# A change to a kernel

A Trainium2 kernel in raw Bass for eight cores. Each change is traced through the code before it is run; then its result is given, and at the end why.

## The inputs

From the reference program:

~~~python
kernel_name = 'mk_adj_preln_d4_adj_r2_ff6ac5'
~~~

The reference program's inputs, by name, type and shape, before any split over the cores:

~~~text
x: float32 [8, 1024, 128]
adj: int32 [1024, 1024]
L0_gnn_Wq: float32 [128, 128]
L0_gnn_bq: float32 [128]
L0_gnn_Wk: float32 [128, 128]
L0_gnn_bk: float32 [128]
L0_gnn_Wv: float32 [128, 128]
L0_gnn_bv: float32 [128]
L0_gnn_Wo: float32 [128, 128]
L0_gnn_bo: float32 [128]
L0_gnn_gamma: float32 [128]
L0_gnn_beta: float32 [128]
L1_gnn_W: float32 [128, 128]
L1_gnn_a: float32 [256, 1]
L2_gnn_W: float32 [128, 128]
L2_gnn_a: float32 [256, 1]
L3_gnn_mlp1_w: float32 [128, 256]
L3_gnn_mlp1_b: float32 [256]
L3_gnn_mlp2_w: float32 [256, 128]
L3_gnn_mlp2_b: float32 [128]
L3_gnn_W_fc: float32 [256, 256]
L3_gnn_a_fc: float32 [512, 1]
L3_gnn_W_hand: float32 [128, 128]
L3_gnn_a_hand: float32 [256, 1]
~~~

## The kernel

This version passes the check below. Parts that the changes do not touch are left out, as marked.

~~~python
import math
from contextlib import ExitStack
import concourse.bass as bass
from concourse import mybir
F32 = mybir.dt.float32
F32R = mybir.dt.float32r
BF16 = mybir.dt.bfloat16
I32 = mybir.dt.int32
ALU = mybir.AluOpType
ACT = mybir.ActivationFunctionType
AX_X = mybir.AxisListType.X
P = 128
N = 1024
F = 128
NT = N // P
PAIRS = NT // 2
PW = 2 * P
HEADS = 4
D = F // HEADS
HALF = 512
HALF_TILES = HALF // P
QC = 4
PIECES = ((0, HALF, 8, 0), (HALF, PW, 4, 8), (HALF + PW, PW, 4, 12))
# ... lines 24 to 29 stand in the diff
AHEAD = 2
WT_RING = 3
CONSTS = 7
NBIAS_AT = 12
# ... lines 34 to 36 left out
W2 = 2 * F
GATS = 3
# ... lines 39 to 45 left out
LOWEST_WEIGHT = math.exp(-2.0 * CLIP)
SCORE_SCALE = 1.0 / math.sqrt(D)
S1, MINUS_S1, STEEP_S1 = F, F + 1, F + 2
FE = F + 3
def layout(widths):
    at, out = 0, {}
# ... lines 52 to 55 left out
FIRST, FIRST_W = layout([("wq", F), ("wk", F), ("wv", F), ("bv", F), ("bq", 1), ("bk", 1)])
LATER, LATER_W = layout(
# ... lines 58 to 66 left out
    def sem(self, name):
        self.sems += 1
        return self.nc.alloc_semaphore(name)
class Norm:
# ... lines 71 to 86 left out
    def vector_stats(self, dve, t):
        dve.wait_ge(self.x_ready, t + 1)
        dve.bn_stats(self.stats[:, t, :], self.x[:, t, :]).then_inc(self.stats_made, 1)
    def vector_mean(self, dve, t):
        dve.wait_ge(self.stats_made, t + 1)
        dve.bn_aggr(self.mv[:, t, :], self.stats[:, t, :]).then_inc(self.mv_made, 1)
    def vector_eps(self, dve, t0, t1):
        dve.wait_ge(self.mv_made, t1)
        dve.tensor_scalar(self.var_eps[:, t0:t1], self.mv[:, t0:t1, 1], LN_EPS, None,
                          ALU.add).then_inc(self.eps_added, t1 - t0)
# ... lines 97 to 106 left out
    def vector_scale(self, dve, t):
        dve.wait_ge(self.rstd_made, t + 1)
        dve.tensor_scalar(self.y[:, t, :], self.x[:, t, :], self.mv[:, t, 0:1], self.rstd[:, t:t + 1],
                          ALU.subtract, ALU.mult).then_inc(self.y_made, 1)
# ... lines 111 to 123 left out
class ZNorm(Norm):
# ... lines 125 to 127 left out
    def vector_stats(self, dve, t):
        self.att.wait_z(dve, t)
        dve.bn_stats(self.stats[:, t, :], self.att.z(t)).then_inc(self.stats_made, 1)
class Gat:
    def __init__(self, c, tag, k, kind, x, x_in, x_out, norm, ps, w, nbias, shared, hT=None, hT_made=None):
        self.k, self.kind, self.x, self.x_in, self.x_out, self.norm = k, kind, x, x_in, x_out, norm
        self.w, self.nbias, self.m = w, nbias, shared
        self.turned, self.acc, self.prep, self.preps, self.own = ps
        self.hT = hT if hT is not None else c.sb(f"{tag}_hT", [P, N])
# ... lines 137 to 143 left out
        self.rden = c.sb(f"{tag}_rden", [P, NT])
        self.s2_done = c.sem(f"{tag}_s2_done")
# ... lines 146 to 151 left out
        self.t_made = c.sem(f"{tag}_t_made")
# ... lines 153 to 156 left out
        self.rden_made = c.sem(f"{tag}_rden_made")
        if kind != "hand":
            self.yT_done = c.sem(f"{tag}_yT_done")
        self.out_made = c.sem(f"{tag}_out_made")
        if kind == "elu":
            self.rest_made = c.sem(f"{tag}_rest_made")
        if kind == "hand":
            self.ev_made = c.sem(f"{tag}_ev_made")
            self.cut_made = c.sem(f"{tag}_cut_made")
            self.exp2_made = c.sem(f"{tag}_exp2_made")
            self.rest_made = c.sem(f"{tag}_rest_made")
            self.sum_made = c.sem(f"{tag}_sum_made")
    def shares(self, p):
        return self.preps <= p < self.own
    def tensor_turn(self, pe, p):
        self.norm.wait_y(pe, 2 * p + 2)
        if self.shares(p):
            pe.wait_ge(self.s2_made, p - self.preps + 1)
        for q in range(2):
            last = pe.transpose(self.prep(p)[0][:, q * P:(q + 1) * P], self.norm.y[:, 2 * p + q, :], self.w["ident"])
        last.then_inc(self.yT_done, 1)
    def scalar_hT(self, act, p):
        act.wait_ge(self.yT_done, p + 1)
        act.activation(self.hT[:, p * PW:(p + 1) * PW], self.prep(p)[0][:, 0:PW], ACT.Relu).then_inc(self.hT_made, 1)
    def tensor_s2(self, pe, p):
        pe.wait_ge(self.hT_made, p + 1)
        if self.shares(p):
# ... lines 184 to 189 stand in the diff
        if self.kind == "hand" and p < self.own:
            pe.wait_ge(self.s2_made, p + 1)
        for q in range(2):
            t = 2 * p + q
            last = pe.matmul(self.prep(p)[1][:, q * FE:(q + 1) * FE], self.hT[:, t * P:(t + 1) * P],
                             self.w["later"][:, LATER[f"W{self.k}"]], start=True, stop=True)
        last.then_inc(self.H_done, 1)
    def tensor_products(self, pe, p):
        self.tensor_s2(pe, p)
        self.tensor_H(pe, p)
    def scalar_s2(self, act, p):
        act.wait_ge(self.s2_done, p + 1)
        act.activation(self.s2row[:, p * PW:(p + 1) * PW], self.prep(p)[0][:, 0:PW], ACT.Copy).then_inc(self.s2_made, 1)
    def scalar_H(self, act, p):
        act.wait_ge(self.H_done, p + 1)
        act.activation(self.H[:, 2 * p:2 * p + 2, :], self.prep(p)[1][:, 0:2 * FE].rearrange("p (t f) -> p t f", t=2),
                       ACT.Copy).then_inc(self.H_made, 1)
    def scalar_products(self, act, p):
        self.scalar_s2(act, p)
        self.scalar_H(act, p)
    def vector_max(self, dve, t):
        if t == 0:
            dve.wait_ge(self.s2_made, PAIRS)
            dve.wait_ge(self.w["nbias_made"], NT)
        if t >= 2:
            dve.wait_ge(self.t_made, t - 1)
        dve.tensor_tensor_reduce(self.m["y"][:, t % 2, :], self.s2row[:], self.nbias[:, t, :], 0.25, LOWEST,
                                 ALU.subtract, ALU.max, self.u[:, t:t + 1]).then_inc(self.y_max, 1)
    def vector_shift(self, dve, t):
        dve.wait_ge(self.y_max, t + 1)
        dve.wait_ge(self.H_made, t // 2 + 1)
        one = slice(t, t + 1)
        dve.scalar_tensor_tensor(out=self.below[:, one], in0=self.u[:, one], scalar=-4.0 * SLOPE,
                                 in1=self.H[:, t, STEEP_S1:STEEP_S1 + 1], op0=ALU.mult,
                                 op1=ALU.add).then_inc(self.below_made, 1)
    def vector_scores(self, dve, t):
        one = slice(t, t + 1)
        if t >= 2:
            dve.wait_ge(self.pr_made, t - 1)
        dve.scalar_tensor_tensor(out=self.m["t"][:, t % 2, :], in0=self.s2row[:],
                                 scalar=self.H[:, t, MINUS_S1:MINUS_S1 + 1], in1=self.m["y"][:, t % 2, :],
                                 op0=ALU.max, op1=ALU.add).then_inc(self.t_made, 1)
# ... lines 232 to 234 left out
    def vector_rden(self, dve, t):
        dve.wait_ge(self.pr_made, t + 1)
        dve.reciprocal(self.rden[:, t:t + 1], self.den[:, t:t + 1]).then_inc(self.rden_made, 1)
    def vector_finish(self, dve, t):
        m = self.m
        if self.kind == "plain":
            dve.wait_ge(self.weighed, t + 1)
            dve.wait_ge(self.rden_made, t + 1)
            dve.scalar_tensor_tensor(out=self.x[:, t, :], in0=self.acc(t), scalar=self.rden[:, t:t + 1],
                                     in1=self.x[:, t, :], op0=ALU.mult, op1=ALU.add).then_inc(self.x_out, 1)
        elif self.kind == "elu":
            dve.wait_ge(self.out_made, t + 1)
            dve.scalar_tensor_tensor(out=m["part"][:, t, :], in0=m["ev"][:, t, :], scalar=1.0, in1=m["rv"][:, t, :],
                                     op0=ALU.min, op1=ALU.add).then_inc(self.rest_made, 1)
# ... lines 249 to 283 stand in the diff
                self.vector_max(dve, t)
                self.vector_shift(dve, t)
                self.vector_scores(dve, t)
            if 1 <= t <= NT:
                self.vector_rden(dve, t - 1)
# ... lines 289 to 292 left out
    def vector_late(self, dve, norm):
# ... lines 294 to 299 left out
        for p in range(PAIRS):
            first, second = 2 * p, 2 * p + 1
            if p == 1:
                self.vector_rden(dve, NT - 1)
            self.vector_out(dve, first)
# ... lines 305 to 310 stand in the diff
                    norm.vector_scale(dve, t)
                self.vector_out(dve, second)
            self.vector_x(dve, second)
            norm.vector_statistics(dve, first, second + 1)
            if 0 < p < PAIRS - 1:
# ... lines 316 to 319 left out
    def vector_out(self, dve, t):
        if self.kind == "elu":
            m = self.m
            dve.wait_ge(self.out_made, t + 1)
            dve.scalar_tensor_tensor(out=m["part"][:, t, :], in0=m["ev"][:, t, :], scalar=1.0, in1=m["rv"][:, t, :],
                                     op0=ALU.min, op1=ALU.add).then_inc(self.rest_made, 1)
    def vector_x(self, dve, t):
        m = self.m
        if self.kind == "elu":
            dve.wait_ge(self.rest_made, t + 1)
            dve.scalar_tensor_tensor(out=self.x[:, t, :], in0=m["part"][:, t, :], scalar=-1.0, in1=self.x[:, t, :],
                                     op0=ALU.add, op1=ALU.add).then_inc(self.x_out, 1)
        else:
            dve.wait_ge(self.out_made, t + 1)
            dve.tensor_tensor(self.x[:, t, :], self.x[:, t, :], m["rv"][:, t, :], ALU.add).then_inc(self.x_out, 1)
    def scalar_exp(self, act, t):
        m = self.m
        act.wait_ge(self.t_made, t + 1)
# ... lines 338 to 347 left out
    def scalar_outs(self, act, t):
        act.wait_ge(self.weighed, t + 1)
        act.wait_ge(self.rden_made, t + 1)
        one = self.rden[:, t:t + 1]
        if self.kind == "plain":
            act.activation(self.m["rv"][:, t, :], self.acc(t), ACT.Copy, scale=one).then_inc(self.out_made, 1)
            return
        exp = act.activation(self.m["ev"][:, t, :], self.acc(t), ACT.Exp, scale=one)
# ... lines 356 to 365 stand in the diff
            if t >= 1:
                self.scalar_evacuate(act, t - 1)
# ... lines 368 to 380 stand in the diff
                self.scalar_exp(act, t)
            if 0 <= t - 1 < NT:
                self.scalar_evacuate(act, t - 1)
            if t < NT:
# ... lines 385 to 390 left out
    def tensor_turned(self, pe, t):
        pe.wait_ge(self.pr_made, t + 1)
        if t == 0:
            pe.wait_ge(self.H_made, PAIRS)
# ... lines 395 to 400 left out
    def tensor_warm(self, pe):
        pe.wait_ge(self.H_made, PAIRS)
        for made, count in ((self.y_max, 1), (self.t_made, 1)):
            pe.wait_ge(made, count)
# ... lines 405 to 410 left out
    def tensor_weigh(self, pe, t):
        pe.wait_ge(self.prT_made, t + 1)
        if t >= 2:
            pe.wait_ge(self.out_made, t - 1)
# ... lines 415 to 418 left out
    def tensor(self, pe, early, late):
        self.tensor_warm(pe)
        for t in range(NT + 7):
            if t < NT:
                self.tensor_turned(pe, t)
            if t == 0:
                self.tensor_fill(pe)
            early(t)
# ... lines 427 to 437 stand in the diff
        self.norm, self.w, self.x_in = norm, w, x_in
        self.yT_ps, self.f1_ps, self.cols_ps, self.o1_ps, self.H_ps, self.acc, self.gT_ps, self.m2_ps = ps
        self.hT = c.sb(f"{tag}_hT", [P, N])
        self.o1T = c.sb(f"{tag}_o1T", [P, 2, N])
        self.H = c.sb(f"{tag}_H", [P, NT, W2 + 3])
# ... lines 443 to 449 left out
        self.rden = c.sb(f"{tag}_rden", [P, NT])
        self.v, self.ev, self.g, self.g2T = shared
        self.o2T = c.sb(f"{tag}_o2T", [P, N])
        self.o2m1 = c.sb(f"{tag}_o2_less_1", [P, NT, F])
# ... lines 454 to 470 left out
        self.rden_made = c.sem(f"{tag}_rden_made")
        self.v_made = c.sem(f"{tag}_v_made")
        self.exp1_made = c.sem(f"{tag}_exp1_made")
        self.cut_made = c.sem(f"{tag}_cut_made")
        self.exp2_made = c.sem(f"{tag}_exp2_made")
        self.g_made = c.sem(f"{tag}_g_made")
        self.gT_done = c.sem(f"{tag}_gT_done")
        self.g2T_made = c.sem(f"{tag}_g2T_made")
        self.m2_done = c.sem(f"{tag}_m2_done")
# ... lines 480 to 485 stand in the diff
            pe.wait_ge(self.o1_made, 2)
        for q in range(2):
            last = pe.transpose(self.yT_ps(p)[:, q * P:(q + 1) * P], self.norm.y[:, 2 * p + q, :], self.w["ident"])
        last.then_inc(self.yT_done, 1)
    def scalar_hT(self, act, p):
        act.wait_ge(self.yT_done, p + 1)
        act.activation(self.hT[:, p * PW:(p + 1) * PW], self.yT_ps(p), ACT.Relu).then_inc(self.hT_made, 1)
# ... lines 493 to 499 left out
    def scalar_o1(self, act, p):
        act.wait_ge(self.o1_done, p + 1)
        b1 = self.w["later"][:, LATER["b1"]]
        for c in range(2):
            act.activation(self.o1T[:, c, p * PW:(p + 1) * PW], self.o1_ps(p)[:, c, :], ACT.Relu,
                           bias=b1[:, c:c + 1]).then_inc(self.o1_made, 1)
    def tensor_cols(self, pe):
        pe.wait_ge(self.x_in, NT - 1)
        pe.wait_ge(self.o1_made, 2 * PAIRS)
# ... lines 509 to 519 left out
    def tensor_H(self, pe, t):
        pe.wait_ge(self.o1_made, 2 * (t // 2) + 2)
        if t in H_AFTER:
            pe.wait_ge(self.H_made, H_AFTER[t])
        if t == 6:
            pe.wait_ge(self.cols_made, 1)
        if t == 7:
            pe.wait_ge(self.x_in, NT)
        at = 0 if t < HALF_TILES else 2
        wfc = self.w["later"][:, LATER["wfc"]].rearrange("p (c n) -> p c n", c=2)
        for c in range(2):
            last = pe.matmul(self.H_ps(t)[:, at:W2 + 2], self.o1T[:, c, t * P:(t + 1) * P], wfc[:, c, at:W2 + 2],
                             start=(c == 0), stop=(c == 1))
        last.then_inc(self.H_done, 1)
    def scalar_H(self, act, t):
        at = 0 if t < HALF_TILES else 2
        act.wait_ge(self.H_done, t + 1)
        act.activation(self.H[:, t, at:W2 + 2], self.H_ps(t)[:, at:W2 + 2], ACT.Copy).then_inc(self.H_made, 1)
    def tensor_f1(self, pe, t0, t1):
        pe.wait_ge(self.H_made, min(t1, HALF_TILES))
# ... lines 540 to 567 left out
    def scalar_factors(self, act):
        act.wait_ge(self.mG_made, 2)
        act.activation(self.E[:], self.H[:, :, 1], ACT.Exp, bias=self.mG[:, 0:1], scale=STEEP).then_inc(self.ED_made, 1)
        act.activation(self.D[:], self.H[:, :, 1], ACT.Exp, bias=self.mG[:, 1:2], scale=SLOPE).then_inc(self.ED_made, 1)
        for k in range(2):
            half = slice(k * HALF, (k + 1) * HALF)
# ... lines 574 to 606 stand in the diff
            if t >= 3:
                self.vector_g2T(dve, t - 1)
            self.vector_cut(dve, t)
# ... lines 610 to 629 stand in the diff
                       bias=self.w["minus1"][:]).then_inc(self.o2_made, 1)
    def scalar(self, act, hand):
        for t in range(NT - 1):
            self.scalar_exp1(act, t)
# ... lines 634 to 636 left out
            if t == 4:
                hand.scalar_s2(act, 0)
                self.scalar_o2(act, 0)
            if t == 5:
                hand.scalar_H(act, 0)
                self.scalar_o2T(act, 1)
# ... lines 643 to 656 stand in the diff
    def tensor_weigh(self, pe, t):
        if t >= 4:
            pe.wait_ge(self.v_made, t - 3)
        if t == 1:
            pe.wait_ge(self.F_made, 2)
        for j in range(NT):
# ... lines 663 to 666 left out
            last = pe.matmul(self.acc(t), self.prT[:, j, t * P:(t + 1) * P], self.H[:, j, 2:W2 + 3], start=(j == 0),
                             stop=(j == NT - 1))
        last.then_inc(self.acc_done, 1)
    def tensor_gT(self, pe, t):
        pe.wait_ge(self.g_made, t + 1)
# ... lines 672 to 679 stand in the diff
            pe.wait_ge(self.o2_made, p)
        w2 = self.w["later"][:, LATER["w2"]].rearrange("p (c n) -> p c n", c=2)
        for c in range(2):
            last = pe.matmul(self.m2_ps(p), w2[:, c, :], self.g2T[:, c, p * PW:(p + 1) * PW], start=(c == 0), stop=(c == 1))
        last.then_inc(self.m2_done, 1)
    def tensor_nat(self, pe, p):
        pe.wait_ge(self.o2T_made, p + 1)
        for q in range(2):
            t = 2 * p + q
            last = pe.transpose(self.m2_ps(p)[:, q * P:(q + 1) * P], self.o2T[:, t * P:(t + 1) * P], self.w["ident"])
        last.then_inc(self.nat_done, 1)
    def tensor(self, pe, hand):
        pe.wait_ge(self.w["ones_made"], 1)
        for t in range(NT):
# ... lines 694 to 703 left out
            if t == 5:
                hand.tensor_H(pe, 0)
                self.tensor_mlp2(pe, 1)
            if t == 6:
                hand.tensor_s2(pe, 1)
# ... lines 709 to 719 stand in the diff
class Jobs:
    def __init__(self):
        self.pre = [("turn", 0, 0), ("q", 0, 0), ("k", 0, 0), ("v", 0, 0), ("turn", 1, 0)]
        self.front = [("k", 1, 0), ("v", 1, 0)]
        self.at = [[] for _ in range(UNITS + 1)]
# ... lines 725 to 745 left out
        first = [6, 0, 1, 4]
        last = [6, 7, 6, 7, 4, 2, 7, 6, 4, 2, 3]
# ... lines 748 to 763 left out
class Attention:
    def __init__(self, c, tmp, tag, x, x_out, norm, y, ps, w, clip_high, adj, first, nbias):
        sb = lambda name, shape, dt=F32: c.sb(f"{tag}_{name}", shape, dt, tmp)
        self.x, self.x_out, self.norm, self.y = x, x_out, norm, y
        self.psum = ps
        self.scores, self.sums = ps[:, 0:4, :], ps[:, 5, :]
        self.w, self.adj, self.first, self.nbias = w, adj, first, nbias
# ... lines 771 to 775 left out
        self.hT = sb("hT", [P, N])
# ... lines 777 to 788 left out
        self.part = sb("part", [P, PARTS, HALF])
# ... lines 790 to 834 left out
    def tensor_job(self, pe, job):
        kind, k, h = job
        i, dst = self.jobs.index[job], self.res(job)
        w, first = self.w, self.first
        cols = slice(k * HALF, (k + 1) * HALF)
# ... lines 840 to 847 left out
        elif kind in "qk":
# ... lines 849 to 856 left out
        elif kind == "setup":
            pe.wait_ge(w["later_here"], 16)
            later = w["later"]
# ... lines 860 to 864 left out
            for c in range(2):
                at = 2 * GATS + 2 * c
# ... lines 867 to 880 left out
        else:
            pe.wait_ge(self.added, ADDS[k])
            start, width, _, _ = PIECES[k]
            for t in range(width // P):
                for s in range(HALF // width):
                    at = s * width + t * P
# ... lines 887 to 890 left out
    def tensor_last_O(self, pe, source):
        self.wait_used(pe, ("R", 3 + source // 2, source % 2))
        rows = self.total[:, 0, :] if source == 0 else self.part[:, part_number(3 + source // 2, source % 2) % PARTS, :]
        for t in range(LAST):
            for s in range(2):
                at = s * PW + t * P
                mm = pe.matmul(self.scores[:, t, 0:F], rows[:, at:at + P], self.w["later"][:, LATER["wo"]],
# ... lines 898 to 902 left out
    def chunks(self, u):
        piece = max(p for p, (_, _, _, unit) in enumerate(PIECES) if unit <= u)
        start, width, _, unit = PIECES[piece]
# ... lines 906 to 925 left out
    def tensor_context(self, pe, u):
        _, width, chunks = self.chunks(u)
# ... lines 928 to 940 left out
        for s, c in enumerate(chunks):
            cols = slice(s * width, (s + 1) * width)
# ... lines 943 to 952 left out
    def tensor(self, pe):
        pe.wait_ge(self.w["ident_made"], 1)
        for made, count in ((0, 3 * WARM), (HALF_TILES, WARM)):
            if made:
                pe.wait_ge(self.norm.stats_made, made)
# ... lines 958 to 987 left out
                if j == ("O", 1, 0):
                    for source in range(2):
                        self.tensor_last_O(pe, source)
                self.tensor_job(pe, j)
# ... lines 992 to 998 stand in the diff
            act.wait_ge(self.qk_done, u + 1)
            if u >= WT_RING:
                act.wait_ge(self.pv_done, u - WT_RING + 1)
            act.activation(self.wt[:, u % WT_RING, 2 * p:2 * p + 2, :], self.scores[:, 2 * p:2 * p + 2, :], ACT.Exp,
                           bias=self.w["minus_clip"][:], scale=SCORE_SCALE).then_inc(self.exp_made, 1)
# ... lines 1004 to 1016 left out
    def scalar_job(self, act, job):
        kind, k, h = job
        if kind in ("turn", "q", "setup", "rows"):
            act.wait_ge(self.work_full, self.jobs.full(job))
        if kind == "turn":
            act.activation(self.hT[:, k * HALF:(k + 1) * HALF], self.res(job),
                           ACT.Relu).then_inc(self.work_used[self.jobs.bank(job)], 1)
        elif kind == "q":
            act.activation(self.qkT["q"][:, k * HALF:(k + 1) * HALF], self.res(job), ACT.Identity,
                           bias=self.first[:, FIRST["bq"]]).then_inc(self.work_used[self.jobs.bank(job)], 1)
# ... lines 1027 to 1034 left out
    def scalar_edge(self, act, c):
        act.wait_ge(self.w["adj_here"][c % ADJ_RING], 16 * (c // ADJ_RING + 1))
        act.activation(self.high_wide[:, c, :], self.adj[:, c % ADJ_RING, 0:HALF], ACT.Identity,
                       bias=self.w["lowest"][:], scale=1.0 - LOWEST_WEIGHT).then_inc(self.wide_made, 1)
    def scalar_hT_bo(self, act):
        act.wait_ge(self.work_full, self.jobs.full(("q", 1, 0)))
        act.wait_ge(self.w["later_here"], 16)
        act.activation(self.hT[:, HALF:N], self.hT[:, HALF:N], ACT.Identity,
                       bias=self.w["later"][:, LATER["boc"]]).then_inc(self.hT_bo, 1)
# ... lines 1044 to 1078 left out
    def vector_edge(self, dve, c):
        dve.wait_ge(self.w["adj_here"][c % ADJ_RING], 16 * (c // ADJ_RING + 1))
        second = self.adj[:, c % ADJ_RING, HALF:N].rearrange("p (q n) -> p q n", q=2)
# ... lines 1082 to 1098 left out
    def vector_job(self, dve, job):
        kind, k, h = job
        if kind in ("turn", "q", "setup", "rows"):
# ... lines 1102 to 1135 left out
        else:
            start, width, _, _ = PIECES[k]
# ... lines 1138 to 1152 left out
    def vector_split(self, dve, g):
        n = GROUPS[g][1]
        cols = self.recT[:, g % 2, :, :].rearrange("p t (h s i) -> p t h s i", h=HEADS, s=2)
# ... lines 1156 to 1171 left out
    def vector_xb(self, dve):
        beta = self.w["later"][:, LATER["beta"]].rearrange("p (o f) -> p o f", o=1).broadcast_to([P, NT, F])
        dve.tensor_tensor(self.xb[:], self.x[:], beta, ALU.add).then_inc(self.xb_made, 1)
# ... lines 1175 to 1182 left out
    def vector_x(self, dve, t):
        dve.wait_ge(self.z_norm.rstd_made, t + 1)
        dve.wait_ge(self.xb_made, 1)
        dve.wait_ge(self.zg_made, t + 1)
        dve.scalar_tensor_tensor(out=self.x[:, t, :], in0=self.hb[:, t, :], scalar=self.z_norm.rstd[:, t:t + 1],
                                 in1=self.xb[:, t, :], op0=ALU.mult, op1=ALU.add).then_inc(self.x_out, 1)
# ... lines 1189 to 1229 left out
                    self.vector_centre(dve, t)
        self.vector_tail(dve, next_norm)
    def vector_tail(self, dve, next_norm):
        z_norm = self.z_norm
# ... lines 1234 to 1239 stand in the diff
        job("R", 3, 1)
# ... lines 1241 to 1247 stand in the diff
        next_norm.vector_minus_mr(dve, 0, HALF_TILES)
        for t in second:
            self.vector_centre(dve, t)
        z_norm.vector_statistics(dve, third[0], NT)
        for t in second:
# ... lines 1253 to 1262 left out
    def gpsimd(self, pool, next_norm):
# ... lines 1264 to 1269 left out
        pool.memset(w["minus1"][:], -1.0).then_inc(self.consts_made, 1)
# ... lines 1271 to 1280 left out
        for i in range(QC):
            pool.tensor_tensor(self.select[:, i, :].rearrange("p (h d) -> p h d", h=HEADS),
                               heads[:, :, 0, i:i + 1].broadcast_to([P, HEADS, D]),
                               heads[:, :, 1, i:i + 1].broadcast_to([P, HEADS, D]), ALU.add).then_inc(self.select_made, 1)
        self.gpsimd_setup(pool)
        second, third = (HALF_TILES, NT - LAST), (NT - LAST, NT)
        for norm, (t0, t1) in ((self.z_norm, (0, HALF_TILES)), (next_norm, (0, HALF_TILES)), (self.z_norm, second),
                               (self.z_norm, third), (next_norm, second), (next_norm, third)):
            norm.gpsimd_rstd(pool, w["minus_half"], t0, t1)
    def gpsimd_setup(self, pool):
        w = self.w
        self.wait_used(pool, ("setup", 0, 0))
        for g in range(GATS):
            wide = w["later"][:, LATER[f"W{g}"]]
            for col, by in ((S1, 1.0), (MINUS_S1, -1.0), (STEEP_S1, STEEP)):
                pool.tensor_scalar(wide[:, col:col + 1], self.setup[:, 2 * g:2 * g + 1], by, 0.0, ALU.mult,
                                   ALU.add).then_inc(w["setup_spread"], 1)
            pool.tensor_copy(w["s2_wide"][:, g, :], self.setup[:, 2 * g + 1:2 * g + 2].broadcast_to([P, P])
                             ).then_inc(w["setup_spread"], 1)
        wfc = w["later"][:, LATER["wfc"]].rearrange("p (c n) -> p c n", c=2)
        for c in range(2):
            at = 2 * GATS + 2 * c
            pool.tensor_copy(wfc[:, c, 0:2], self.setup[:, at:at + 2]).then_inc(w["setup_spread"], 1)
    SETUP_STEPS = 4 * GATS + 2
def program(nc, x_in, adj_in, adjT_in, first_in, later_in, out):
    with ExitStack() as ctx:
# ... lines 1307 to 1309 left out
        later = c.sb("later", [P, LATER_W])
        ident = c.sb("ident", [P, P])
        clip_high = c.sb("clip_high", [P, NT, N])
        nbias = c.sb("nbias", [P, NT, N], BF16)
        bounds = c.sb("bounds", [P, 3])
        w = {"later": later, "ident_t": ident, "ident": ident[:], "s2_wide": c.sb("s2_wide", [P, GATS, P]),
             "minus1": c.sb("minus1", [P, 1]), "far": bounds[:, 0:1],
             "minus_clip": bounds[:, 1:2], "lowest": bounds[:, 2:3],
             "minus_half": c.sb("minus_half", [P, NT])}
# ... lines 1319 to 1324 left out
        x1, x2, x3, x4 = (c.sem(f"x{k}_ready") for k in (1, 2, 3, 4))
        x_loaded = c.sem("x_loaded")
        psum = ctx.enter_context(nc.psum_tensor("psum", [P, 8, HALF], F32))
        norm0 = Norm(c, "ln0", x, y, x_loaded)
        norm1 = Norm(c, "ln1", x, y, x1, by_act=NT - LAST)
        norm2 = Norm(c, "ln2", x, y, x2)
        norm3 = Norm(c, "ln3", x, y, x3)
        turned = lambda t: psum[:, 2 * (t % 2):2 * (t % 2) + 2, :].rearrange("p a n -> p (a n)")
        shared = {}
        def gat_ps(*preps, last=None):
            own = PAIRS if last is None else PAIRS - 1
            prep = lambda p: [psum[:, bank, :] for bank in (last if p >= own else preps[p % len(preps)])]
            return turned, lambda t: psum[:, 4 + t % 2, 0:F], prep, len(preps), own
        gat1 = Gat(c, "gat1", 0, "elu", x, x1, x2, norm1, gat_ps((4, 5), (2, 3)), w, nbias, shared)
        with ExitStack() as tmp:
            first = c.sb("first", [P, FIRST_W], F32, tmp)
# ... lines 1341 to 1347 stand in the diff
                 lambda p: two(psum[:, (6, 0, 1, 6)[p], :]),
                 lambda t: psum[:, (7, 2, 3, 7, 2, 3, 4, 5)[t], 0:W2 + 2],
                 lambda t: psum[:, t % 4, 0:W2 + 1], lambda t: two(psum[:, 4 + t % 2, 0:PW]),
                 lambda p: psum[:, (6, 6, 6, 0)[p], 0:PW])
        fc = Fc(c, "fc", x3, norm3, fc_ps, w, clip_high, (None, None, None, None))
        hand = Gat(c, "hand", 2, "hand", x, x3, x4, None, gat_ps((7, 7), last=(1, 2)), w, nbias, shared, fc.o2T, fc.o2T_made)
# ... lines 1354 to 1357 left out
        fc.v, fc.ev, fc.g = (c.sb(f"fc_{n}", [P, 3, W2]) for n in ("v", "ev", "g"))
        fc.g2T = c.sb("fc_g2T", [P, 2, N])
# ... lines 1360 to 1362 left out
        def _(sp):
# ... lines 1364 to 1368 left out
            sp.dma_start(first[:], first_in).then_inc(w["first_here"], 16)
            for k in range(2):
                sp.wait_ge(x_here[k], 16)
                sp.sem_inc(x_loaded, HALF_TILES)
                if k == 0:
                    for t in range(ADJ_RING):
                        load_adj(adjT_in, t)
                    sp.dma_start(later[:], later_in).then_inc(w["later_here"], 16)
# ... lines 1377 to 1390 left out
            sp.wait_ge(stored, 16 * PAIRS)
        @block.gpsimd
        def _(pool):
            att.gpsimd(pool, norm1)
            pool.wait_ge(x1, NT)
            pool.memset(fc.H[:, :, W2 + 2:W2 + 3], 1.0).then_inc(w["ones_made"], 1)
            for t in range(0, NT, 2):
                norm2.gpsimd_rstd(pool, w["minus_half"], t, t + 2)
# ... lines 1399 to 1407 stand in the diff
                def before(i):
                    if 0 <= i - 1 < NT:
                        norm.vector_stats(dve, i - 1)
                    if EAGER <= i - 1 < NT:
                        norm.vector_mean(dve, i - 1)
# ... lines 1413 to 1416 left out
                def after(i):
# ... lines 1418 to 1421 left out
                    if 0 <= i - 1 < EAGER:
                        norm.vector_eps(dve, i - 1, i)
                return before, after
            att.vector(dve, norm1)
# ... lines 1426 to 1432 stand in the diff
        @block.scalar
        def _(act):
            def gat_early(nxt):
                def early(t):
# ... lines 1437 to 1446 stand in the diff
                    fc.scalar_hT(act, 0)
                if t == NT + 1:
                    fc.scalar_o1(act, 0)
            att.scalar(act, norm1)
# ... lines 1451 to 1478 left out
        def _(pe):
            def gat_early(nxt):
                def early(t):
                    if t == NT:
                        nxt.tensor_turn(pe, 0)
                return early
# ... lines 1485 to 1494 stand in the diff
                    fc.tensor_turn(pe, 0)
            def fc_late(t):
                if t == NT:
                    fc.tensor_o1(pe, 0)
            att.tensor(pe)
            pe.wait_ge(att.ctx_out, UNITS)
            pe.wait_ge(att.sums_out, len(GROUPS))
            att.wait_used(pe, ("O", 1, 0))
# ... lines 1503 to 1513 stand in the diff
                gat1.tensor_s2(pe, p)
            for p in range(2, PAIRS):
                gat1.tensor_H(pe, p)
            gat1.tensor(pe, gat_early(gat2), gat_late(gat2))
# ... lines 1518 to 1530 left out
def kernel(**inputs):
# ... lines 1532 to 1537 left out
    def cols(v):
# ... lines 1539 to 1541 left out
    def side_by_side(parts, where, width):
        block = np.zeros((P, width), np.float32)
        for name, a in parts.items():
            at = where[name]
# ... lines 1546 to 1549 left out
    first = side_by_side({"wq": L0("Wq").T, "wk": L0("Wk").T, "wv": L0("Wv").T, "bv": rows(L0("bv")), "bq": cols(L0("bq")),
# ... lines 1551 to 1563 left out
    later = side_by_side(parts, LATER, LATER_W)
# ... lines 1565 to 1572 left out
~~~

## The check

Each version is built for the chip and then run in the instruction-level simulator with its race detector on. The run must end, and the outputs must be finite and agree with the reference within bounds. A version can fail by a data race, a semaphore race, a deadlock, NaN or inf, wrong values, a read of memory that it has not written, or a refusal by the build. The simulator fills memory that was never written with NaN and refuses most reads of bytes that still belong to an earlier tile.

## Change 1, to the kernel above

~~~diff
--- before.py
+++ after.py
@@ -24,6 +24,7 @@
 UNITS = 16
 GROUPS = ((0, 4), (4, 4), (8, 4), (12, 2), (14, 2))
 LAST = 2
+X_EARLY = 3
 ADJ_RING = 4
 PARTS = 4
 WARM = 8
@@ -184,6 +185,13 @@
             pe.wait_ge(self.H_made, p - self.preps + 1)
         pe.matmul(self.prep(p)[0][:, 0:PW], self.w["s2_wide"][:, self.k, :], self.hT[:, p * PW:(p + 1) * PW], start=True,
                   stop=True).then_inc(self.s2_done, 1)
+    def tensor_last_s2(self, pe, q, half_made):
+        p, at = PAIRS - 1, q * P
+        pe.wait_ge(half_made, 1 if q == 0 else PAIRS)
+        mm = pe.matmul(self.prep(p)[0][:, at:at + P], self.w["s2_wide"][:, self.k, :],
+                       self.hT[:, p * PW + at:p * PW + at + P], start=True, stop=True)
+        if q == 1:
+            mm.then_inc(self.s2_done, 1)
     def tensor_H(self, pe, p):
         if self.shares(p):
             pe.wait_ge(self.H_made, p - self.preps + 1)
@@ -249,35 +257,51 @@
             dve.wait_ge(self.rest_made, t + 1)
             dve.scalar_tensor_tensor(out=self.x[:, t, :], in0=m["part"][:, t, :], scalar=-1.0, in1=self.x[:, t, :],
                                      op0=ALU.add, op1=ALU.add).then_inc(self.x_out, 1)
-        else:
-            dve.wait_ge(self.exp2_made, t + 1)
-            dve.wait_ge(self.rest_made, t + 1)
-            dve.tensor_tensor(m["part"][:, t, :], m["part"][:, t, :], m["ev"][:, t, :],
-                              ALU.add).then_inc(self.sum_made, 1)
-            dve.wait_ge(self.sum_made, t + 1)
-            dve.scalar_tensor_tensor(out=self.x[:, t, :], in0=m["part"][:, t, :], scalar=0.0, in1=self.x[:, t, :],
-                                     op0=ALU.max, op1=ALU.add).then_inc(self.x_out, 1)
-    def vector_cut(self, dve, t):
-        dve.wait_ge(self.ev_made, t + 1)
-        dve.tensor_scalar(self.m["ev"][:, t, :], self.m["ev"][:, t, :], 1.0, None, ALU.min).then_inc(self.cut_made, 1)
-    def vector_hand(self, dve):
+    def vector_cut(self, dve, t0, t1):
+        dve.wait_ge(self.ev_made, t1)
+        ev = self.m["ev"][:, t0:t1, :]
+        dve.tensor_scalar(ev, ev, 1.0, None, ALU.min).then_inc(self.cut_made, t1 - t0)
+    def vector_rest(self, dve, t0, t1, less, less_made):
+        dve.wait_ge(self.out_made, t1)
+        dve.wait_ge(less_made, (t1 + 1) // 2)
+        dve.tensor_tensor(self.m["part"][:, t0:t1, :], self.m["rv"][:, t0:t1, :], less[:, t0:t1, :],
+                          ALU.add).then_inc(self.rest_made, t1 - t0)
+    def vector_sum(self, dve, t0, t1):
+        part = self.m["part"][:, t0:t1, :]
+        dve.wait_ge(self.exp2_made, t1)
+        dve.wait_ge(self.rest_made, t1)
+        dve.tensor_tensor(part, part, self.m["ev"][:, t0:t1, :], ALU.add).then_inc(self.sum_made, t1 - t0)
+    def vector_last_x(self, dve, t0, t1):
+        x = self.x[:, t0:t1, :]
+        dve.wait_ge(self.sum_made, t1)
+        dve.scalar_tensor_tensor(out=x, in0=self.m["part"][:, t0:t1, :], scalar=0.0, in1=x, op0=ALU.max,
+                                 op1=ALU.add).then_inc(self.x_out, t1 - t0)
+    def vector_hand(self, dve, less, less_made):
         for t in range(NT):
             self.vector_max(dve, t)
             self.vector_shift(dve, t)
             self.vector_scores(dve, t)
             if t >= 1:
                 self.vector_rden(dve, t - 1)
-        for t in range(NT - 2):
-            if t == NT - 3:
-                self.vector_rden(dve, NT - 1)
-            self.vector_cut(dve, t)
-        for t in range(3):
-            self.vector_finish(dve, t)
-        self.vector_cut(dve, NT - 2)
-        for t in range(3, NT - 1):
-            self.vector_finish(dve, t)
-        self.vector_cut(dve, NT - 1)
-        self.vector_finish(dve, NT - 1)
+        rest = lambda t0, t1: self.vector_rest(dve, t0, t1, less, less_made)
+        (a0, a1), (b0, b1) = THREES
+        self.vector_cut(dve, a0, a1)
+        rest(a0, a1)
+        self.vector_rden(dve, NT - 1)
+        self.vector_cut(dve, b0, b1)
+        rest(b0, b1)
+        self.vector_sum(dve, a0, a1)
+        self.vector_last_x(dve, a0, a1)
+        self.vector_cut(dve, NT - 2, NT - 1)
+        self.vector_sum(dve, b0, b1)
+        rest(NT - 2, NT - 1)
+        self.vector_last_x(dve, b0, b1)
+        self.vector_cut(dve, NT - 1, NT)
+        self.vector_sum(dve, NT - 2, NT - 1)
+        self.vector_last_x(dve, NT - 2, NT - 1)
+        rest(NT - 1, NT)
+        self.vector_sum(dve, NT - 1, NT)
+        self.vector_last_x(dve, NT - 1, NT)
     def vector(self, dve, before, after):
         for t in range(NT + 6):
             if t < NT:
@@ -305,6 +329,18 @@
             if p < PAIRS - 1:
                 self.vector_out(dve, second)
                 self.vector_x(dve, first)
+            elif self.kind == "elu":
+                self.vector_x(dve, first)
+                norm.vector_stats(dve, first)
+                norm.vector_mean(dve, first)
+                self.vector_out(dve, second)
+                self.vector_x(dve, second)
+                norm.vector_stats(dve, second)
+                norm.vector_mean(dve, second)
+                norm.vector_eps(dve, first, second + 1)
+                for t in (first - 2, first - 1):
+                    norm.vector_scale(dve, t)
+                break
             else:
                 self.vector_x(dve, first)
                 for t in (first - 2, first - 1):
@@ -356,10 +392,10 @@
         if self.kind == "hand":
             exp.then_inc(self.ev_made, 1)
         act.activation(self.m["rv"][:, t, :], self.acc(t), ACT.Relu, scale=one).then_inc(self.out_made, 1)
-    def scalar_exp2(self, act, t):
-        act.wait_ge(self.cut_made, t + 1)
-        ev = self.m["ev"][:, t, :]
-        act.activation(ev, ev, ACT.Exp, bias=self.w["minus1"][:]).then_inc(self.exp2_made, 1)
+    def scalar_exp2(self, act, t0, t1):
+        act.wait_ge(self.cut_made, t1)
+        ev = self.m["ev"][:, t0:t1, :]
+        act.activation(ev, ev, ACT.Exp, bias=self.w["minus1"][:]).then_inc(self.exp2_made, t1 - t0)
     def scalar_hand(self, act):
         for t in range(NT):
             self.scalar_exp(act, t)
@@ -368,13 +404,12 @@
             if t >= 2:
                 self.scalar_outs(act, t - 2)
         self.scalar_evacuate(act, NT - 1)
-        for t in range(3):
-            self.scalar_exp2(act, t)
+        for t0, t1 in THREES:
+            self.scalar_exp2(act, t0, t1)
         self.scalar_outs(act, NT - 2)
-        for t in range(3, NT - 1):
-            self.scalar_exp2(act, t)
+        self.scalar_exp2(act, NT - 2, NT - 1)
         self.scalar_outs(act, NT - 1)
-        self.scalar_exp2(act, NT - 1)
+        self.scalar_exp2(act, NT - 1, NT)
     def scalar(self, act, early, late):
         for t in range(NT + 7):
             if t < NT:
@@ -427,11 +462,7 @@
             if 0 <= t - 1 < NT:
                 self.tensor_weigh(pe, t - 1)
             late(t)
-    def gpsimd_rest(self, pool, t, less, less_made, made):
-        pool.wait_ge(self.out_made, t + 1)
-        pool.wait_ge(less_made, made)
-        pool.tensor_tensor(self.m["part"][:, t, :], self.m["rv"][:, t, :], less[:, t, :],
-                           ALU.add).then_inc(self.rest_made, 1)
+THREES = ((0, 3), (3, 6))
 H_AFTER = {3: 1, 4: 2, 5: 3}
 class Fc:
     def __init__(self, c, tag, x_in, norm, ps, w, big, shared):
@@ -480,6 +511,7 @@
         self.o2T_made = c.sem(f"{tag}_o2T_made")
         self.nat_done = c.sem(f"{tag}_nat_done")
         self.o2_made = c.sem(f"{tag}_o2_made")
+        self.o2T_half = c.sem(f"{tag}_o2T_half")
     def tensor_turn(self, pe, p):
         pe.wait_ge(self.norm.y_made, 2 * p + 2)
         if p == 3:
@@ -574,33 +606,39 @@
             act.wait_ge(self.f1_done, k + 1)
             act.activation(self.F_row[:, half], self.f1_ps[:, half], ACT.Exp, bias=self.mG[:, 0:1],
                            scale=-STEEP).then_inc(self.F_made, 1)
-    def vector_v(self, dve, t):
-        acc = self.acc(t)
+    def vector_rden(self, dve, t):
         dve.wait_ge(self.acc_done, t + 1)
-        dve.reciprocal(self.rden[:, t:t + 1], acc[:, W2:W2 + 1]).then_inc(self.rden_made, 1)
+        dve.reciprocal(self.rden[:, t:t + 1], self.acc(t)[:, W2:W2 + 1]).then_inc(self.rden_made, 1)
+    def vector_v(self, dve, t, c=None):
+        cols = slice(0, W2) if c is None else slice(c * P, (c + 1) * P)
         dve.wait_ge(self.rden_made, t + 1)
         if t >= 3:
             dve.wait_ge(self.g_made, t - 2)
-        dve.tensor_scalar(self.v[:, t % 3, :], acc[:, 0:W2], self.rden[:, t:t + 1], None,
+        dve.tensor_scalar(self.v[:, t % 3, cols], self.acc(t)[:, cols], self.rden[:, t:t + 1], None,
                           ALU.mult).then_inc(self.v_made, 1)
-    def vector_cut(self, dve, t):
-        dve.wait_ge(self.exp1_made, t + 1)
-        ev = self.ev[:, t % 3, :]
+    def vector_cut(self, dve, t, c=None):
+        cols = slice(0, W2) if c is None else slice(c * P, (c + 1) * P)
+        dve.wait_ge(self.exp1_made, t + (c or 0) + 1)
+        ev = self.ev[:, t % 3, cols]
         dve.tensor_scalar(ev, ev, 1.0, None, ALU.min).then_inc(self.cut_made, 1)
-    def vector_g(self, dve, t):
-        dve.wait_ge(self.exp2_made, t + 1)
+    def vector_g(self, dve, t, c=None):
+        cols = slice(0, W2) if c is None else slice(c * P, (c + 1) * P)
+        dve.wait_ge(self.exp2_made, t + (c or 0) + 1)
         if t >= 3:
             dve.wait_ge(self.gT_done, t - 2)
-        dve.scalar_tensor_tensor(out=self.g[:, t % 3, :], in0=self.v[:, t % 3, :], scalar=0.0,
-                                 in1=self.ev[:, t % 3, :], op0=ALU.max, op1=ALU.add).then_inc(self.g_made, 1)
-    def vector_g2T(self, dve, t):
-        dve.wait_ge(self.gT_done, t + 1)
-        dve.scalar_tensor_tensor(out=self.g2T[:, :, t * P:(t + 1) * P], in0=self.gT_ps(t), scalar=-1.0,
-                                 in1=self.o1T[:, :, t * P:(t + 1) * P], op0=ALU.add,
+        dve.scalar_tensor_tensor(out=self.g[:, t % 3, cols], in0=self.v[:, t % 3, cols], scalar=0.0,
+                                 in1=self.ev[:, t % 3, cols], op0=ALU.max, op1=ALU.add).then_inc(self.g_made, 1)
+    def vector_g2T(self, dve, t, c=None):
+        both = slice(0, 2) if c is None else c
+        dve.wait_ge(self.gT_done, t + (c or 0) + 1)
+        dve.scalar_tensor_tensor(out=self.g2T[:, both, t * P:(t + 1) * P],
+                                 in0=self.gT_ps(t) if c is None else self.half_gT(t, c), scalar=-1.0,
+                                 in1=self.o1T[:, both, t * P:(t + 1) * P], op0=ALU.add,
                                  op1=ALU.add).then_inc(self.g2T_made, 1)
     def vector(self, dve):
         self.vector_factors(dve)
-        for t in range(NT):
+        for t in range(NT - 1):
+            self.vector_rden(dve, t)
             self.vector_v(dve, t)
             if t == 2:
                 self.vector_g2T(dve, 0)
@@ -610,20 +648,40 @@
             if t == 2:
                 self.vector_g2T(dve, 1)
             self.vector_g(dve, t)
-        self.vector_g2T(dve, NT - 1)
-    def scalar_exp1(self, act, t):
-        act.wait_ge(self.v_made, t + 1)
+        self.vector_last(dve)
+    def vector_last(self, dve):
+        last = NT - 1
+        self.vector_rden(dve, last)
+        for c in range(2):
+            self.vector_v(dve, last, c)
+        self.vector_g2T(dve, last - 1)
+        for c in range(2):
+            self.vector_cut(dve, last, c)
+        for c in range(2):
+            self.vector_g(dve, last, c)
+        for c in range(2):
+            self.vector_g2T(dve, last, c)
+    def scalar_exp1(self, act, t, c=None):
+        cols = slice(0, W2) if c is None else slice(c * P, (c + 1) * P)
+        act.wait_ge(self.v_made, t + (c or 0) + 1)
         if t >= 3:
             act.wait_ge(self.g_made, t - 2)
-        act.activation(self.ev[:, t % 3, :], self.v[:, t % 3, :], ACT.Exp).then_inc(self.exp1_made, 1)
-    def scalar_exp2(self, act, t):
-        act.wait_ge(self.cut_made, t + 1)
-        ev = self.ev[:, t % 3, :]
+        act.activation(self.ev[:, t % 3, cols], self.v[:, t % 3, cols], ACT.Exp).then_inc(self.exp1_made, 1)
+    def scalar_exp2(self, act, t, c=None):
+        cols = slice(0, W2) if c is None else slice(c * P, (c + 1) * P)
+        act.wait_ge(self.cut_made, t + (c or 0) + 1)
+        ev = self.ev[:, t % 3, cols]
         act.activation(ev, ev, ACT.Exp, bias=self.w["minus1"][:]).then_inc(self.exp2_made, 1)
     def scalar_o2T(self, act, p):
         act.wait_ge(self.m2_done, p + 1)
         act.activation(self.o2T[:, p * PW:(p + 1) * PW], self.m2_ps(p), ACT.Relu,
                        bias=self.w["later"][:, LATER["b2"]]).then_inc(self.o2T_made, 1)
+    def scalar_last_o2T(self, act, q):
+        p, at = PAIRS - 1, q * P
+        act.wait_ge(self.m2_done, p + q + 1)
+        out = act.activation(self.o2T[:, p * PW + at:p * PW + at + P], self.m2_ps(p)[:, at:at + P], ACT.Relu,
+                             bias=self.w["later"][:, LATER["b2"]])
+        out.then_inc(self.o2T_half if q == 0 else self.o2T_made, 1)
     def scalar_o2(self, act, p):
         act.wait_ge(self.nat_done, p + 1)
         act.activation(self.o2m1[:, 2 * p:2 * p + 2, :], self.m2_ps(p).rearrange("p (t f) -> p t f", t=2), ACT.Identity,
@@ -643,14 +701,17 @@
             if t == 6:
                 hand.scalar_s2(act, 1)
                 self.scalar_o2(act, 1)
-        self.scalar_exp1(act, NT - 1)
+        for c in range(2):
+            self.scalar_exp1(act, NT - 1, c)
+        for c in range(2):
+            self.scalar_exp2(act, NT - 1, c)
         hand.scalar_H(act, 1)
-        self.scalar_exp2(act, NT - 1)
         self.scalar_o2T(act, 2)
+        self.scalar_last_o2T(act, 0)
         hand.scalar_s2(act, 2)
-        self.scalar_o2T(act, 3)
+        self.scalar_last_o2T(act, 1)
+        hand.scalar_s2(act, 3)
         self.scalar_o2(act, 2)
-        hand.scalar_s2(act, 3)
         hand.scalar_H(act, 2)
         self.scalar_o2(act, 3)
         hand.scalar_H(act, 3)
@@ -672,8 +733,24 @@
         if t >= 2:
             pe.wait_ge(self.g2T_made, t - 1)
         for c in range(2):
-            last = pe.transpose(self.gT_ps(t)[:, c, :], self.g[:, t % 3, c * P:(c + 1) * P], self.w["ident"])
-        last.then_inc(self.gT_done, 1)
+            if t == NT - 1:
+                pe.wait_ge(self.g_made, t + c + 1)
+                pe.wait_ge(self.g2T_made, t + c - 1)
+            one = pe.transpose(self.half_gT(t, c), self.g[:, t % 3, c * P:(c + 1) * P], self.w["ident"])
+            if c == 1 or t == NT - 1:
+                one.then_inc(self.gT_done, 1)
+    def half_gT(self, t, c):
+        return self.gT_ps(t - (1 if t == NT - 1 and c == 1 else 0))[:, c, :]
+    def tensor_last_mlp2(self, pe, q):
+        p, at = PAIRS - 1, q * P
+        if q == 1:
+            pe.wait_ge(self.o2T_half, 1)
+        w2 = self.w["later"][:, LATER["w2"]].rearrange("p (c n) -> p c n", c=2)
+        for c in range(2):
+            pe.wait_ge(self.g2T_made, NT - 1 if q == 0 else NT + c)
+            last = pe.matmul(self.m2_ps(p)[:, at:at + P], w2[:, c, :], self.g2T[:, c, p * PW + at:p * PW + at + P],
+                             start=(c == 0), stop=(c == 1))
+        last.then_inc(self.m2_done, 1)
     def tensor_mlp2(self, pe, p):
         pe.wait_ge(self.g2T_made, 2 * p + 2)
         if 1 <= p < PAIRS - 1:
@@ -709,11 +786,13 @@
                 self.tensor_nat(pe, 1)
         hand.tensor_H(pe, 1)
         self.tensor_mlp2(pe, 2)
+        self.tensor_last_mlp2(pe, 0)
         self.tensor_gT(pe, NT - 1)
         hand.tensor_s2(pe, 2)
-        self.tensor_mlp2(pe, 3)
+        self.tensor_last_mlp2(pe, 1)
+        hand.tensor_last_s2(pe, 0, self.o2T_half)
         self.tensor_nat(pe, 2)
-        hand.tensor_s2(pe, 3)
+        hand.tensor_last_s2(pe, 1, self.o2T_made)
         hand.tensor_H(pe, 2)
         self.tensor_nat(pe, 3)
         hand.tensor_H(pe, 3)
@@ -992,7 +1071,7 @@
         for source in range(2, 4):
             self.tensor_last_O(pe, source)
         self.wait_used(pe, ("rows", 4, 0))
-        for _ in range(WARM):
+        for _ in range(2 * WARM):
             pe.transpose(self.psum[:, 7, 0:P], self.w["ident"], self.w["ident"])
     def scalar_exp(self, act, u):
         for p in range(2):
@@ -1234,6 +1313,8 @@
         second, third = range(HALF_TILES, HALF_TILES + LAST), range(NT - LAST, NT)
         job = lambda *j: self.vector_job(dve, j)
         self.vector_add(dve, 2, 2)
+        for t in range(X_EARLY):
+            self.vector_x(dve, t)
         job("sumsT", 4, 0)
         job("R", 2, 3)
         job("R", 3, 0)
@@ -1241,7 +1322,7 @@
         job("R", 4, 0)
         self.vector_add(dve, 2, 3)
         job("R", 4, 1)
-        for t in range(HALF_TILES):
+        for t in range(X_EARLY, HALF_TILES):
             self.vector_x(dve, t)
         next_norm.vector_statistics(dve, 0, HALF_TILES)
         z_norm.vector_statistics(dve, second[0], second[-1] + 1)
@@ -1341,7 +1422,7 @@
             adj = c.sb("adj", [P, ADJ_RING, N], I32, tmp)
             att = Attention(c, tmp, "att", x, x1, norm0, y,
                             psum, w, clip_high, adj, first, nbias)
-        gat2 = Gat(c, "gat2", 1, "plain", x, x2, x3, norm2, gat_ps((6, 7), last=(0, 1)), w, nbias, shared)
+        gat2 = Gat(c, "gat2", 1, "plain", x, x2, x3, norm2, gat_ps((6, 7), (0, 1), (2, 3), (4, 5)), w, nbias, shared)
         two = lambda ap: ap.rearrange("p (c n) -> p c n", c=2)
         fc_ps = (lambda p: psum[:, (6, 0, 1, 6)[p], 0:PW], psum[:, 0:2, :].rearrange("p a n -> p (a n)"),
                  psum[:, 4, 0:2 * HALF_TILES].rearrange("p (t k) -> p t k", k=2),
@@ -1399,9 +1480,6 @@
             for t in range(0, NT, 2):
                 norm3.gpsimd_rstd(pool, w["minus_half"], t, t + 2)
             fc.gpsimd_G(pool)
-            pool.wait_ge(hand.t_made, NT)
-            for t in range(NT):
-                hand.gpsimd_rest(pool, t, fc.o2m1, fc.o2_made, t // 2 + 1)
         @block.vector
         def _(dve):
             def norm_behind(norm):
@@ -1426,7 +1504,7 @@
             gat1.vector_late(dve, norm2)
             gat2.vector_late(dve, norm3)
             fc.vector(dve)
-            hand.vector_hand(dve)
+            hand.vector_hand(dve, fc.o2m1, fc.o2_made)
         def pair_at(t, lag):
             p = (t - lag) // 2
             return p if 0 <= p < PAIRS and (t - lag) % 2 == 0 else None
@@ -1437,10 +1515,13 @@
                     if t == NT:
                         nxt.scalar_hT(act, 0)
                     if t == NT + 1:
-                        nxt.scalar_products(act, 0)
-                        for p in range(1, PAIRS):
-                            nxt.scalar_hT(act, p)
-                            nxt.scalar_products(act, p)
+                        for p in range(PAIRS):
+                            nxt.scalar_s2(act, p)
+                            if p == PAIRS - 2:
+                                nxt.scalar_hT(act, p + 1)
+                            nxt.scalar_H(act, p)
+                            if p < PAIRS - 2:
+                                nxt.scalar_hT(act, p + 1)
                 return early
             def fc_early(t):
                 if t == NT:
@@ -1485,10 +1566,13 @@
             def gat_late(nxt):
                 def late(t):
                     if t == NT:
-                        nxt.tensor_products(pe, 0)
-                        for p in range(1, PAIRS):
-                            nxt.tensor_turn(pe, p)
-                            nxt.tensor_products(pe, p)
+                        for p in range(PAIRS):
+                            nxt.tensor_s2(pe, p)
+                            if p == PAIRS - 2:
+                                nxt.tensor_turn(pe, p + 1)
+                            nxt.tensor_H(pe, p)
+                            if p < PAIRS - 2:
+                                nxt.tensor_turn(pe, p + 1)
                 return late
             def fc_early(t):
                 if t == NT:
@@ -1503,11 +1587,11 @@
             pe.wait_ge(w["setup_spread"], Attention.SETUP_STEPS)
             for p in range(2):
                 gat1.tensor_turn(pe, p)
+                for _ in range(WARM // 2):
+                    pe.transpose(psum[:, 7, 0:P], w["ident"], w["ident"])
                 gat1.tensor_s2(pe, p)
             for p in range(2):
                 gat1.tensor_H(pe, p)
-            for _ in range(WARM):
-                pe.transpose(psum[:, 7, 0:P], w["ident"], w["ident"])
             for p in range(2, PAIRS):
                 gat1.tensor_turn(pe, p)
             for p in range(2, PAIRS):
~~~

### Trace

Step 1. The hunks in order.
- `X_EARLY = 3`.
- `tensor_last_s2`: the hand layer's pair 3 in two halves.
- Hand vector chain in groups (0,3), (3,6), 6, 7. The sum of rv and `less` moves from `gpsimd_rest` to `vector_rest`.
- `vector_late`: a new elu branch for p = 3, ending in `break`.
- `scalar_exp2` grouped; `THREES`.
- New semaphore `o2T_half`.
- Fc: `vector_rden` split out, and tile 7 split by column half c in v, exp1, cut, exp2, g, gT, g2T.
- Fc: pair 3 of mlp2 and o2T split by tile q.
- ACT and PE tails reordered.
- Warm transposes in bank 7: 16 in attention, 4+4 in gat1.
- `vector_tail`: x tiles 0..2 earlier.
- gat2 preps become (6,7),(0,1),(2,3),(4,5), and its turn/s2/H order changes on both engines.

Step 2. Hand vector and scalar order. Vector: cut(0,3), rest(0,3), rden(7), cut(3,6), rest(3,6), sum(0,3), x, cut(6), sum(3,6), rest(6), x, cut(7), and so on. ACT: outs 0..5, exp2(0,3), exp2(3,6), outs(6), exp2(6), outs(7), exp2(7). cut(6) needs `ev_made` 7 from outs(6), which follows exp2(3,6), which needs `cut_made` 6, already issued. cut(7) needs outs(7), behind exp2(6), which needs `cut_made` 7. outs(7) needs `rden_made` 8, given by rden(7) early. No cycle.

Step 3. Data of that chain. Does `(t1 + 1) // 2` cover `less`? t1 = 3 gives 2 (pairs 0,1), 6 gives 3, 7 and 8 give 4; each covers the last tile read. The sum waits for `exp2_made` and `rest_made` at t1, and `vector_last_x` waits for `sum_made` t1. Increments of t1-t0 keep the totals at 8. x4's increments all come from one engine.

Step 4. The removed Pool block carried `pool.wait_ge(hand.t_made, NT)`. Could `part` now be written too soon? `vector_rest` stands behind `vector_scores(7)` in the vector queue, gat1's `vector_out` and `vector_x` use `part` from the same queue, and norm2's `vector_stats` has since waited there for x2 at 8, which gat1's last `vector_x` raises. Whether `part` shares bytes with another buffer is in left-out lines. No printed line shows an overlap.

Step 5. The elu branch. p = 3: out(6), x(6), stats(6), mean(6), out(7), x(7), stats(7), mean(7), eps(6,8), scale(4), scale(5). Stats waits for x_ready 7 and 8, mean for `stats_made`, eps for `mv_made` 8, and eps adds 2, which Pool's rstd(6,8) needs. scale(4) and scale(5) use rstd from p = 2's eps. Scales 6 and 7 must come after the loop, in lines 316 to 319. Those four lines must hold the middle pairs' scaling and presumably this; they are left out.
y 6 now depends on gat1's outs(7). ACT's hT(2) sits in early(9), where the old hT(3) already needed y 8 and so outs(7); outs(7) therefore precedes it. No new cycle.

Step 6. Fc tile 7 counts. v: 7+2 = 9; exp1(7,c) waits for 8 and 9. The same holds for cut, exp2 and g with `t + (c or 0) + 1`. Slot 7 % 3 = 1 was last used by tile 4: `g_made` 5 covers v and ev, and `gT_done` 5 covers g. `vector_g2T` order is 0,1 at t=2, then 2..5, then 6 in `vector_last`, then (7,0), (7,1): total 9.

Step 7. gT(7) in PSUM. Half 0 goes to bank 5 after `g2T_made` 6, so g2T(5) has read it. Half 1 goes to `gT_ps(6)`, bank 4, after `g2T_made` 7, so g2T(6) has read it. Can the vector read of half 0 meet PE's write of half 1? They are banks 5 and 4, so the bank rule on the Trainium skill's PSUM page is kept. g2T(7,1) reads `half_gT(7, 1)`, the same place. Shapes are [P,128] on all three operands.

Step 8. mlp2 of pair 3, bank 0. q=0 waits for `g2T_made` 7, meaning tile 6 is whole; acc(4), the bank's earlier use, was read by v(4) long before. q=1 waits for `o2T_half` 1, so ACT has finished reading columns 0:128, then for g2T 8 and 9 per c. `m2_done` reaches 3, 4, 5, and `scalar_last_o2T` waits for p+q+1 = 4, 5. The second start clears bits, not data, and the first half is complete.

Step 9. hand pair 3, bank 1. last_s2(0) waits for `o2T_half`, which implies g2T 7 and so v(5) has read bank 1. last_s2(1) waits for `o2T_made` 4, given by the q=1 half. Only that one increments `s2_done`, to 4. PE completes matmuls in order, so s2(3) on ACT reads both halves. nat(3) writes bank 0 only after `o2T_made` 4; PE also waited for `o2T_half`.

Step 10. Tail deadlock. PE: H(1), mlp2(2), last_mlp2(0), gT(7), s2(2), last_mlp2(1), last_s2(0), nat(2), last_s2(1), H(2), nat(3), H(3). ACT: exp1 x2, exp2 x2, H(1), o2T(2), half 0, s2(2), half 1, s2(3), o2(2), H(2), o2(3), H(3). ACT's exps need only vector v and cut, and cut follows g2T(6), fed by gT(6). s2(2) gets o2T 3 and `H_made` 2. ACT's half 1 needs `m2_done` 5, after s2(2) on PE. Every wait points backward.

Step 11. gat2 banks. preps = 4 and own = 4, so `shares` is never true and four distinct bank pairs serve four pairs. Banks 0-3 held gat1's turned tiles; weigh(7) waits for `prT_made` 8 before late(8). Banks 4 and 5 held acc(6) and acc(7): turn(3) waits for y 8, which needs x(7), `rest_made`, then `out_made` 8, issued after both ACT reads. That closes the reuse. gat2's own turned(0) and warm wait for `H_made` 4, and `pr_made` lies behind `s2_made` 4.

Step 12. gat2 order. PE: s2(0) H(0) turn(1) s2(1) H(1) turn(2) s2(2) turn(3) H(2) s2(3) H(3). ACT: s2(0) H(0) hT(1) s2(1) H(1) hT(2) s2(2) hT(3) H(2) s2(3) H(3). These match one for one.

Step 13. Early `vector_x(0..2)` waits for rstd, `xb_made` and `zg_made`. Nothing in the printed tail before the old position made these for tiles 0..3, so they come from ahead of the tail. Pool's first rstd does not depend on the moved jobs. The x overwrite follows `xb_made`.

Step 14. Warm transposes use bank 7 after `wait_used(("rows", 4, 0))`; gat1's preps use 4, 5, 2, 3. One more semaphore is allocated, and the total cannot be formed from printed lines.

Step 15. No fault was found. The riskiest new access is gat2's turn(3) into bank 4 without a sharing wait, closed by `self.norm.wait_y(pe, 2 * p + 2)`. Next is gT(7)'s second half in bank 4, closed by `pe.wait_ge(self.g2T_made, t + c - 1)`. What remains open is in left-out lines. The forecast is that the version should pass.

Verdict before the run: it passes the check (chance of passing: 86 in 100).

### Result

The version passed the check.

## Why change 1 passed

A near version failed with a data race:

~~~text
PsumBankConflict: PSUM bank conflict (core 0): DVE READ(psum) and the earlier PE WRITE(psum) both use PSUM bank 5, partitions 0-31, and nothing orders them: the earlier instruction is PE instruction #921 and engine DVE is only synchronized with PE instructions through #920.
Prior Instruction I-3083 :  PE Matmult wait:S[fc_g_made]>=9 out=[dt.float32@psum_set+2688:[[4096, 128], [1, 128]]] in=[dt.float32@ident_set:[[128, 128], [1, 128]], dt.float32@fc_g_set+384:[[768, 128], [1, 128]]] start_tensor_calc=True stop_tensor_calc=True is_transpose=True tile_size=(128, 128) tile_position=(0, 0)  update:S[fc_gT_done]++1
[cut]
~~~

From that version to this one:

~~~diff
--- before.py
+++ after.py
@@ -630,7 +630,8 @@
                                  in1=self.ev[:, t % 3, cols], op0=ALU.max, op1=ALU.add).then_inc(self.g_made, 1)
     def vector_g2T(self, dve, t, c=None):
-        both = slice(0, 2) if c is None else slice(c, c + 1)
+        both = slice(0, 2) if c is None else c
         dve.wait_ge(self.gT_done, t + (c or 0) + 1)
-        dve.scalar_tensor_tensor(out=self.g2T[:, both, t * P:(t + 1) * P], in0=self.gT_ps(t)[:, both, :], scalar=-1.0,
+        dve.scalar_tensor_tensor(out=self.g2T[:, both, t * P:(t + 1) * P],
+                                 in0=self.gT_ps(t) if c is None else self.half_gT(t, c), scalar=-1.0,
                                  in1=self.o1T[:, both, t * P:(t + 1) * P], op0=ALU.add,
                                  op1=ALU.add).then_inc(self.g2T_made, 1)
@@ -735,9 +736,14 @@
             if t == NT - 1:
                 pe.wait_ge(self.g_made, t + c + 1)
-            one = pe.transpose(self.gT_ps(t)[:, c, :], self.g[:, t % 3, c * P:(c + 1) * P], self.w["ident"])
+                pe.wait_ge(self.g2T_made, t + c - 1)
+            one = pe.transpose(self.half_gT(t, c), self.g[:, t % 3, c * P:(c + 1) * P], self.w["ident"])
             if c == 1 or t == NT - 1:
                 one.then_inc(self.gT_done, 1)
+    def half_gT(self, t, c):
+        return self.gT_ps(t - (1 if t == NT - 1 and c == 1 else 0))[:, c, :]
     def tensor_last_mlp2(self, pe, q):
         p, at = PAIRS - 1, q * P
+        if q == 1:
+            pe.wait_ge(self.o2T_half, 1)
         w2 = self.w["later"][:, LATER["w2"]].rearrange("p (c n) -> p c n", c=2)
         for c in range(2):
~~~

The place most easily broken is the split of tile 7's transpose. The rule, from the message and the PSUM page, is that two engines may not touch one bank in the same 32-partition quadrant unordered, even at different columns.

In the near version both halves went to `self.gT_ps(t)[:, c, :]`, which for t = 7 is bank 5. The message shows this: output offset 2688 = 5 × 512 + 128, the c = 1 half in bank 5, written by PE #921 after `fc_g_made` >= 9. The DVE read is `vector_g2T(7, 0)`: it waits only for `gT_done` 8, which half 0's transpose gives, matching "through #920". The bank's earlier reads wait for lower counts, and `vector_g2T(7, 1)` waits for 9.

Now `half_gT(7, 1)` uses `gT_ps(6)`, bank 4, so reading half 0 in bank 5 cannot meet that write. Bank 4 is free because `pe.wait_ge(self.g2T_made, t + c - 1)` asks for 7, so g2T(6) has read it. `vector_g2T(7, 1)` reads the same `half_gT(t, c)` after `gT_done` 9. Before the change, `gT_done` rose once, after both halves.

The near version also lacked `pe.wait_ge(self.o2T_half, 1)`. In the passing version it keeps PE's second half of bank 0 behind ACT's read of the first. What its absence alone would report was not run.

On a chip. No chip run of this version is shown, and a pass in the simulator leaves that open.

The trace in hindsight. The forecast was right. Step 7 decided it: "They are banks 5 and 4", with `g2T_made` 7 guarding bank 4. Step 8 closed the bank 0 pair through `o2T_half`.

Step 10 is false in "ACT's exps need only vector v and cut": `scalar_exp1` at t = 7 also waits for `g_made` 5. Vector makes that at tile 4, so no cycle follows.

Step 5 guessed the scaling of tiles 6 and 7; step 13 inferred the early x inputs; steps 4 and 14 left the sharing of `part` and the semaphore total open. The pass settles these for the simulator and build only.

To carry over. When one completion count over a PSUM tile is split so that a reader starts after the first half, check that the second half's write goes to another bank or waits for that reader, and that the other bank's last reader is waited for.
